# First raw-Bass version of a fused cross-attention and feed-forward layer, with hand-placed semaphores, rotating PSUM banks and double-buffered chunks

A Trainium2 kernel in raw Bass, reviewed for correctness before it was run.

## The reference

~~~python
import numpy as np
import jax
import jax.numpy as jnp
def _softmax(x, axis=-1):
    return jax.nn.softmax(x, axis=axis)
def _gelu(x):
    return jax.nn.gelu(x, approximate=True)
def _silu(x):
    return jax.nn.silu(x)
def _sigmoid(x):
    return jax.nn.sigmoid(x)
def _layernorm(x, axis=-1, eps=1e-05):
    m = jnp.mean(x, axis=axis, keepdims=True)
    v = jnp.var(x, axis=axis, keepdims=True)
    return (x - m) / jnp.sqrt(v + eps)
def _scatter_add(tgt, idx, src, axis=0):
    return tgt.at[idx].add(src)
def _segment_sum(src, seg, n):
    return jax.ops.segment_sum(src, seg, n)
kernel_name = 'mk_xattn_ffn_d1_seqx_r4_955240'
def setup_inputs(seed: int=0):
    np.random.seed(seed)
    _w = jnp.asarray
    def _rec_inputs():
        import jax
        import jax.numpy as jnp
        _rk = jax.random.key(seed)
        x = -0.0002928 + 1 * jax.random.normal(jax.random.fold_in(_rk, 1), (2, 1024, 256), jnp.float32)
        _lenS = 1024 - jax.random.randint(jax.random.fold_in(_rk, 7), (2,), 0, max(1, 1024 // 4) + 1, jnp.int32)
        _lenS2 = 77 - jax.random.randint(jax.random.fold_in(_rk, 8), (2,), 0, max(1, 77 // 4) + 1, jnp.int32)
        _ctx_1024P = jax.random.normal(jax.random.fold_in(_rk, 11), (2, 16, 256), jnp.float32)
        _ctx_1024c = jax.random.dirichlet(jax.random.fold_in(_rk, 511), 0.3 * jnp.ones((16,), jnp.float32), (2, 77))
        _ctx_1024t = jnp.einsum('bsk,bkd->bsd', _ctx_1024c, _ctx_1024P)
        _ctx_1024t = _ctx_1024t * jax.lax.rsqrt(jnp.mean(jnp.square(_ctx_1024t)) + 1e-12) * 0.953939
        ctx_1024 = -1.39393e-06 + 0.999914 * (_ctx_1024t + 0.3 * jax.random.normal(jax.random.fold_in(_rk, 611), (2, 77, 256), jnp.float32))
        _validS = jnp.arange(1024)[None, :] < _lenS[:, None]
        _validS2 = jnp.arange(77)[None, :] < _lenS2[:, None]
        _causal = jnp.tril(jnp.ones((1024, 1024), dtype=bool))
        mask_1x1xSxS2_fk0 = jnp.where(jnp.broadcast_to(_validS2[0:1, None, None, :], (1, 1, 1024, 77)), 0.0, 1.0).astype(jnp.float32)
        return (x, ctx_1024, mask_1x1xSxS2_fk0)
    x, ctx_1024, mask_1x1xSxS2_fk0 = _rec_inputs()
    def _L0_xattn_setup():
        import jax, jax.numpy as jnp
        import numpy as np
        B, T, E, H = (2, 512, 256, 16)
        key = jax.random.key(seed)
        ks = jax.random.split(key, 8)
        std = 1.0 / np.sqrt(E)
        x = jax.random.normal(ks[0], (B, T, E), dtype=jnp.float32)
        y = jax.random.normal(ks[1], (B, T, E), dtype=jnp.float32)
        mask = jnp.tril(jnp.ones((T, T), dtype=jnp.float32))[None, None]
        Wq = jax.random.normal(ks[2], (E, E), dtype=jnp.float32) * std
        Wk = jax.random.normal(ks[3], (E, E), dtype=jnp.float32) * std
        Wv = jax.random.normal(ks[4], (E, E), dtype=jnp.float32) * std
        Wo = jax.random.normal(ks[5], (E, E), dtype=jnp.float32) * std
        bq = jnp.zeros((E,), jnp.float32)
        bk = jnp.zeros((E,), jnp.float32)
        bv = jnp.zeros((E,), jnp.float32)
        bo = jnp.zeros((E,), jnp.float32)
        return {'x': x, 'y': y, 'mask': mask, 'Wq': Wq, 'bq': bq, 'Wk': Wk, 'bk': bk, 'Wv': Wv, 'bv': bv, 'Wo': Wo, 'bo': bo, 'num_heads': H}
    _L0_xattn_all = _L0_xattn_setup()
    _L0_xattn_in = {k: v for k, v in _L0_xattn_all.items() if k in ('Wq', 'bq', 'Wk', 'bk', 'Wv', 'bv', 'Wo', 'bo')}
    del _L0_xattn_all
    def _L0_ffn_setup():
        import jax, jax.numpy as jnp
        import numpy as np
        B, S, D, F, E = (2, 512, 256, 1024, 8)
        LN_EPS = 1e-05
        def _xavier(key, shape, fan_in, fan_out):
            a = np.sqrt(6.0 / (fan_in + fan_out))
            return jax.random.uniform(key, shape, jnp.float32, -a, a)
        key = jax.random.key(seed)
        ks = jax.random.split(key, 8)
        tgt = jax.random.normal(ks[0], (B, S, D), jnp.float32)
        router_w = _xavier(ks[1], (E, D), D, E)
        router_b = jnp.zeros((E,), jnp.float32)
        w1 = _xavier(ks[2], (E, D, F), D, F)
        b1 = jnp.zeros((E, F), jnp.float32)
        w2 = _xavier(ks[3], (E, F, D), F, D)
        b2 = jnp.zeros((E, D), jnp.float32)
        gamma = jnp.ones((D,), jnp.float32)
        beta = jnp.zeros((D,), jnp.float32)
        return {'tgt': tgt, 'router_w': router_w, 'router_b': router_b, 'w1': w1, 'b1': b1, 'w2': w2, 'b2': b2, 'gamma': gamma, 'beta': beta}
    _L0_ffn_all = _L0_ffn_setup()
    _L0_ffn_in = {k: v for k, v in _L0_ffn_all.items() if k in ('router_w', 'router_b', 'w1', 'b1', 'w2', 'b2', 'gamma', 'beta')}
    del _L0_ffn_all
    return {'x': x, 'ctx_1024': ctx_1024, 'mask_1x1xSxS2_fk0': mask_1x1xSxS2_fk0, 'L0_xattn_Wq': _L0_xattn_in['Wq'], 'L0_xattn_bq': _L0_xattn_in['bq'], 'L0_xattn_Wk': _L0_xattn_in['Wk'], 'L0_xattn_bk': _L0_xattn_in['bk'], 'L0_xattn_Wv': _L0_xattn_in['Wv'], 'L0_xattn_bv': _L0_xattn_in['bv'], 'L0_xattn_Wo': _L0_xattn_in['Wo'], 'L0_xattn_bo': _L0_xattn_in['bo'], 'L0_ffn_router_w': _L0_ffn_in['router_w'], 'L0_ffn_router_b': _L0_ffn_in['router_b'], 'L0_ffn_w1': _L0_ffn_in['w1'], 'L0_ffn_b1': _L0_ffn_in['b1'], 'L0_ffn_w2': _L0_ffn_in['w2'], 'L0_ffn_b2': _L0_ffn_in['b2'], 'L0_ffn_gamma': _L0_ffn_in['gamma'], 'L0_ffn_beta': _L0_ffn_in['beta']}
def reference(x, ctx_1024, mask_1x1xSxS2_fk0, L0_xattn_Wq, L0_xattn_bq, L0_xattn_Wk, L0_xattn_bk, L0_xattn_Wv, L0_xattn_bv, L0_xattn_Wo, L0_xattn_bo, L0_ffn_router_w, L0_ffn_router_b, L0_ffn_w1, L0_ffn_b1, L0_ffn_w2, L0_ffn_b2, L0_ffn_gamma, L0_ffn_beta):
    import jax
    import jax.numpy as jnp
    def _L0_xattn_ref(x, y, mask, Wq, bq, Wk, bk, Wv, bv, Wo, bo, num_heads):
        import jax, jax.numpy as jnp
        import numpy as np
        B, T, E, H = (2, 512, 256, 16)
        Bx, Tq, Emb = x.shape
        Tkv = y.shape[1]
        d = Emb // num_heads
        q = (x @ Wq + bq).reshape(Bx, Tq, num_heads, d)
        k = (y @ Wk + bk).reshape(Bx, Tkv, num_heads, d)
        v = (y @ Wv + bv).reshape(Bx, Tkv, num_heads, d)
        scale = 1.0 / np.sqrt(d).astype(np.float32)
        att = scale * jnp.einsum('bthd,bThd->bhtT', q, k)
        att = att * mask - 10000000000.0 * (1.0 - mask)
        att = jax.nn.softmax(att, axis=-1)
        out = jnp.einsum('bhtT,bThd->bthd', att, v).reshape(Bx, Tq, Emb)
        return out @ Wo + bo
    def _L0_ffn_ref(tgt, router_w, router_b, w1, b1, w2, b2, gamma, beta):
        import jax, jax.numpy as jnp
        import numpy as np
        B, S, D, F, E = (2, 512, 256, 1024, 8)
        LN_EPS = 1e-05
        def _xavier(key, shape, fan_in, fan_out):
            a = np.sqrt(6.0 / (fan_in + fan_out))
            return jax.random.uniform(key, shape, jnp.float32, -a, a)
        logits = jnp.einsum('bsd,ed->bse', tgt, router_w) + router_b
        rw = jax.nn.softmax(logits, axis=-1)
        rw = jnp.zeros_like(rw).at[..., 0].set(1.0)
        h = jax.nn.relu(jnp.einsum('bsd,edf->besf', tgt, w1) + b1[None, :, None, :])
        eo = jnp.einsum('besf,efd->besd', h, w2) + b2[None, :, None, :]
        tgt2 = jnp.einsum('besd,bse->bsd', eo, rw)
        x = tgt + tgt2
        mean = jnp.mean(x, axis=-1, keepdims=True)
        var = jnp.mean(jnp.square(x - mean), axis=-1, keepdims=True)
        return (x - mean) * jax.lax.rsqrt(var + LN_EPS) * gamma + beta
    x = x + _L0_xattn_ref(_layernorm(x, axis=-1), ctx_1024, mask_1x1xSxS2_fk0, L0_xattn_Wq, L0_xattn_bq, L0_xattn_Wk, L0_xattn_bk, L0_xattn_Wv, L0_xattn_bv, L0_xattn_Wo, L0_xattn_bo, 16)
    x = x + _L0_ffn_ref(_layernorm(x, axis=-1), L0_ffn_router_w, L0_ffn_router_b, L0_ffn_w1, L0_ffn_b1, L0_ffn_w2, L0_ffn_b2, L0_ffn_gamma, L0_ffn_beta)
    return x
_drawn_inputs = setup_inputs
def setup_inputs(seed=0):
    import zlib
    import numpy as np
    out = dict(_drawn_inputs(seed))
    spreads = {'L0_xattn_bq': (0.0, 0.414),
     'L0_xattn_bk': (0.0, 0.8),
     'L0_xattn_bv': (0.0, 0.1),
     'L0_xattn_bo': (0.0, 0.1),
     'L0_ffn_router_b': (0.0, 0.1),
     'L0_ffn_b1': (0.0, 0.1),
     'L0_ffn_b2': (0.0, 0.1),
     'L0_ffn_gamma': (1.0, 0.2),
     'L0_ffn_beta': (0.0, 0.1)}
    factors = {}
    for name, (base, spread) in spreads.items():
        noise = np.random.default_rng([zlib.crc32(name.encode()), seed]).standard_normal(out[name].shape)
        drawn = base * np.exp(spread * noise) if base else spread * noise
        out[name] = jnp.asarray(drawn.astype(out[name].dtype))
    for name, factor in factors.items():
        out[name] = (out[name] * factor).astype(out[name].dtype)
    return out
~~~

## The kernel

A first version; none has passed the check yet.

The kernel computes layer norm, cross-attention over 77 context tokens with 16 heads, a residual, a second norm, expert 0 of the feed-forward block, a final norm and a residual, over four chunks of 512 tokens. Block-diagonal K and V operands let several heads share one matmul, and the mask is accumulated into the scores as a bf16 matmul of 0 or -2^60. The feed-forward matmuls use a hi/lo float32r split with three products. Python queues record each engine's program with explicit marks, so that scores of one chunk overlap the feed-forward work of the previous one.

~~~python
from contextlib import ExitStack
import numpy as np
import concourse.bass as bass
from concourse import mybir
F32 = mybir.dt.float32
F32R = mybir.dt.float32r
BF16 = mybir.dt.bfloat16
ALU = mybir.AluOpType
ACT = mybir.ActivationFunctionType
AX_X = mybir.AxisListType.X
P = 128
E = 256
NT = 16
NC = 4
H = 16
D = 16
TK = 77
F = 1024
G = 8 * TK
EPS = 1e-5
BIG = float(2.0 ** 60)
KROWS = [128, 128, 128, 128, G - 512]
class Engine:
    def __init__(self, sem):
        self.sem, self.count, self.queue, self.seen = sem, 0, [], {}
    def wait(self, *marks):
        for sem, value in marks:
            if self.seen.get(sem.name, 0) < value:
                self.seen[sem.name] = value
                self.queue.append(lambda e, sem=sem, value=value: e.wait_ge(sem, value))
    def run(self, what):
        self.queue.append(what)
    def signal(self, what):
        self.count += 1
        self.queue.append(lambda e: what(e).then_inc(self.sem, 1))
        return (self.sem, self.count)
    def play(self, e):
        for what in self.queue:
            what(e)
class Banks:
    def __init__(self, pe, tensors):
        self.pe, self.tensors, self.at, self.read = pe, tensors, 0, [None] * len(tensors)
    def take(self):
        n = self.at % len(self.tensors)
        self.at += 1
        if self.read[n] is not None:
            self.pe.wait(self.read[n])
        return n, self.tensors[n]
    def free(self, n, mark):
        self.read[n] = mark
def build(nc, x, ctx_in, mask, Wq, bq, Wk, bk, Wv, bv, Wo, bo, w1, b1, w2, b2, gamma, beta, const, out):
    stack = ExitStack()
    with stack:
        def sb(name, shape, dt=F32):
            return stack.enter_context(nc.sbuf_tensor(name, shape, dt))
        def ps(name, shape, dt=F32):
            return stack.enter_context(nc.psum_tensor(name, shape, dt))
        def sem(name):
            return stack.enter_context(nc.semaphore(name))
        cst = sb("cst", [P, 176])
        ident = cst[:, 0:128]
        bmask = cst[:, 128:136]
        vmask = cst[:, 136:176]
        rep = sb("rep", [TK, 4 * TK])
        repb = sb("repb", [TK, 4 * TK], BF16)
        identb = sb("identb", [P, P], BF16)
        mrow = sb("mrow", [P, 8, TK])
        crow = sb("crow", [P, 8, TK], BF16)
        cT = sb("cT", [TK, 1024], BF16)
        rows = sb("rows", [14, P])
        cols = sb("cols", [P, 14])
        bq4 = sb("bq4", [P, 2])
        bo_r = sb("bo_r", [P, E])
        b2_r = sb("b2_r", [P, E])
        ga_r = sb("ga_r", [P, E])
        be_r = sb("be_r", [P, E])
        wq = sb("wq", [P, 2, E])
        wk = sb("wk", [P, 2, E])
        wv = sb("wv", [P, 2, E])
        wo = sb("wo", [P, 2, E])
        ctx = sb("ctx", [TK, 2, E])
        ctxT = sb("ctxT", [P, 2, 2, TK])
        kT = sb("kT", [P, 2, 2 * TK])
        vsb = sb("vsb", [TK, 2, E])
        Kb = sb("Kb", [P, 2, 2, G])
        Vb = sb("Vb", [P, 2, 5, E])
        w1h = sb("w1h", [P, 2048], F32R)
        w1l = sb("w1l", [P, 2048], F32R)
        w2h = sb("w2h", [P, 2048], F32R)
        w2l = sb("w2l", [P, 2048], F32R)
        xin = sb("xin", [P, NT, E])
        xn = sb("xn", [P, 4, E])
        xnT = sb("xnT", [P, 2, 512])
        qT = sb("qT", [P, 2, 2, 512])
        Pm = sb("Pm", [P, 4, 2, G])
        PT = sb("PT", [P, 3, 512])
        aT = sb("aT", [P, 2, 512])
        x1 = sb("x1", [P, 2, 4, E])
        xn2 = sb("xn2", [P, 2, 4, E])
        w1raw = xn2[:, :, :, :].rearrange("p a n e -> p (a n e)")
        w2raw = x1[:, :, :, :].rearrange("p a n e -> p (a n e)")
        x2h = sb("x2h", [P, 2, 512], F32R)
        x2l = sb("x2l", [P, 2, 512], F32R)
        hr = sb("hr", [P, 2, 512])
        hh = sb("hh", [P, 8, 512], F32R)
        hl = sb("hl", [P, 8, 512], F32R)
        yb = sb("yb", [P, 2, 2, E])
        mx = sb("mx", [P, 2, 8])
        dn = sb("dn", [P, 2, 8])
        rd = sb("rd", [P, 2, 8])
        st = sb("st", [P, 4, 6])
        mv = sb("mv", [P, 4, 2])
        ve = sb("ve", [P, 4])
        rs = sb("rs", [P, 4])
        mh = sb("mh", [P, 4])
        S = [ps("S0", [P, 2, 512]), ps("S1", [P, 2, 512])]
        W = [ps(f"W{i}", [P, 512]) for i in range(4)]
        pe = Engine(sem("pe_done"))
        dve = Engine(sem("dve_done"))
        act = Engine(sem("act_done"))
        pool = Engine(sem("pool_done"))
        sp = Engine(sem("sp_done"))
        bank = Banks(pe, W)
        def load(name, dst, src, eng=sp):
            s = sem("ld_" + name)
            eng.run(lambda e: e.dma_start(dst, src).then_inc(s, 16))
            return (s, 16)
        def wview(w):
            return w.rearrange("(k p) n -> p k n", p=P)
        def row_all(v):
            return v.partition_broadcast(P)
        x_v = x.rearrange("b (n p) e -> p (b n) e", p=P)
        o_v = out.rearrange("b (n p) e -> p (b n) e", p=P)
        ld_c = load("c", cst[:, :], const)
        ld_x = [load("x0", xin[:, 0:4, :], x_v[:, 0:4, :])]
        ld_ctx = load("ctx", ctx[:, :, :], ctx_in.rearrange("b t e -> t b e"), act)
        s_rows = sem("ld_rows")
        for r0, n, v in ((0, 2, bq), (2, 2, bk), (4, 2, bv), (6, 8, b1[0, :])):
            act.run(lambda e, r0=r0, n=n, v=v: e.dma_start(
                rows[r0:r0 + n, :], v.rearrange("(k p) -> k p", p=P)).then_inc(s_rows, 16))
        ld_rows = (s_rows, 64)
        ld_wk = load("wk", wk[:, :, :], wview(Wk), act)
        ld_wq = load("wq", wq[:, :, :], wview(Wq))
        ld_wv = load("wv", wv[:, :, :], wview(Wv), act)
        ld_m = load("m", mrow[:, :, :], mask[0, 0].rearrange("(n p) t -> p n t", p=P))
        ld_bo = load("bo", bo_r[:, :], row_all(bo))
        ld_wo = load("wo", wo[:, :, :], wview(Wo))
        ld_w1 = load("w1", w1raw.rearrange("p (k n) -> p k n", k=2), wview(w1[0]))
        ld_w2 = load("w2", w2raw.rearrange("p (k n) -> p k n", k=8), wview(w2[0]))
        ld_x.append(load("x1", xin[:, 4:8, :], x_v[:, 4:8, :]))
        ld_b2 = load("b2", b2_r[:, :], row_all(b2[0]))
        ld_ga = load("ga", ga_r[:, :], row_all(gamma))
        ld_be = load("be", be_r[:, :], row_all(beta))
        ld_x.append(load("x2", xin[:, 8:12, :], x_v[:, 8:12, :]))
        ld_x.append(load("x3", xin[:, 12:16, :], x_v[:, 12:16, :]))
        dve.wait(ld_c)
        t_idb = dve.signal(lambda e: e.tensor_copy(identb[:, :], ident))
        id77 = cst[0:TK, 0:TK].unsqueeze(1).to_broadcast([TK, 4, TK])
        t_rep = dve.signal(lambda e: e.tensor_copy(rep[:, :].rearrange("p (r t) -> p r t", t=TK), id77))
        t_repb = dve.signal(lambda e: e.tensor_copy(repb[:, :].rearrange("p (r t) -> p r t", t=TK), id77))
        t_mh = pool.signal(lambda e: e.memset(mh[:, :], -0.5))
        def rstd(marks, free_rs):
            dve.wait(*marks)
            for n in range(4):
                m = dve.signal(lambda e, n=n: e.bn_aggr(mv[:, n, :], st[:, n, :]))
            dve.wait(m)
            m = dve.signal(lambda e: e.tensor_scalar(ve[:, :], mv[:, :, 1], EPS, None, ALU.add))
            pool.wait(m, t_mh)
            return pool.signal(lambda e: e.tensor_tensor(rs[:, :], ve[:, :], mh[:, :], ALU.pow))
        t_xnT = [None] * NC
        t_qT = [None] * NC
        t_xb = [None] * NC
        t_xnc = [None] * NC
        last = {"xn_read": [], "xnT_read": [], "qT_read": {}, "stat": None, "P_read": [], "aT_read": [],
                "xb_read": {}, "x1_read": {}, "xn2_read": {}, "x2_read": [], "h_read": [], "yb_read": {},
                "ob_read": {}, "xn2b_read": {}, "x1b_read": {}, "PT_read": {}, "hr_read": {}, "S_read": {},
                "rd": {}}
        def norm1(c):
            dve.wait(ld_x[c])
            for n in range(4):
                m = dve.signal(lambda e, n=n: e.bn_stats(st[:, n, :], xin[:, 4 * c + n, :]))
            r = rstd([m], None)
            dve.wait(r, *last["xn_read"])
            for n in range(4):
                m = dve.signal(lambda e, n=n: e.tensor_scalar(
                    xn[:, n, :], xin[:, 4 * c + n, :], mv[:, n, 0:1], rs[:, n:n + 1], ALU.subtract, ALU.mult))
            t_xnc[c] = [m]
            pe.wait(m, ld_c)
            for k in range(2):
                b, t = bank.take()
                for n in range(4):
                    f = lambda e, n=n, t=t, k=k: e.transpose(t[:, n * 128:(n + 1) * 128], xn[:, n, k * 128:(k + 1) * 128], ident)
                    m = pe.signal(f) if n == 3 else pe.run(f)
                act.wait(m, *last["xnT_read"])
                a = act.signal(lambda e, t=t, k=k: e.copy(xnT[:, k, :], t[:, :]))
                bank.free(b, a)
            last["xn_read"] = [m]
            t_xnT[c] = a
        def xbias(c):
            pool.wait(ld_bo, *t_xnc[c])
            for n in range(4):
                t_xb[c] = pool.signal(lambda e, n=n: e.tensor_tensor(xin[:, 4 * c + n, :], xin[:, 4 * c + n, :], bo_r[:, :], ALU.add))
        def qproj(c):
            pe.wait(t_xnT[c], ld_wq)
            for m_ in range(2):
                b, t = bank.take()
                pe.run(lambda e, t=t, m_=m_: e.matmul(t[:, :], wq[:, 0, m_ * 128:(m_ + 1) * 128], xnT[:, 0, :], start=True, stop=False))
                m = pe.signal(lambda e, t=t, m_=m_: e.matmul(t[:, :], wq[:, 1, m_ * 128:(m_ + 1) * 128], xnT[:, 1, :], start=False, stop=True))
                act.wait(m, t_bq4, *last["qT_read"].get(c % 2, []))
                a = act.signal(lambda e, t=t, m_=m_: e.activation(qT[:, c % 2, m_, :], t[:, :], ACT.Identity, bias=bq4[:, m_:m_ + 1], scale=0.25))
                bank.free(b, a)
            last["xnT_read"] = [m]
            t_qT[c] = a
        pe.wait(ld_rows, ld_c)
        b, t = bank.take()
        m = pe.signal(lambda e, t=t: e.transpose(t[:, 0:14], rows[:, :], cst[0:14, 0:14]))
        dve.wait(m)
        t_cols = dve.signal(lambda e, t=t: e.tensor_copy(cols[:, :], t[:, 0:14]))
        bank.free(b, t_cols)
        dve.wait(t_cols)
        t_bq4 = dve.signal(lambda e: e.tensor_scalar(bq4[:, :], cols[:, 0:2], 0.25, None, ALU.mult))
        norm1(0)
        qproj(0)
        xbias(0)
        pe.wait(ld_ctx)
        b, t = bank.take()
        for bb in range(2):
            for k in range(2):
                m = pe.signal(lambda e, t=t, bb=bb, k=k: e.transpose(
                    t[:, (2 * k + bb) * TK:(2 * k + bb + 1) * TK], ctx[:, bb, k * 128:(k + 1) * 128], cst[0:TK, 0:TK]))
        act.wait(m)
        t_ctxT = act.signal(lambda e, t=t: e.copy(ctxT[:, :, :, :].rearrange("p k b t -> p (k b t)"), t[:, 0:4 * TK]))
        bank.free(b, t_ctxT)
        pe.wait(t_ctxT, ld_wk)
        t_Kb = {}
        for g in range(2):
            b, t = bank.take()
            for k in range(2):
                f = lambda e, t=t, g=g, k=k: e.matmul(
                    t[:, 0:2 * TK], wk[:, k, g * 128:(g + 1) * 128], ctxT[:, k, :, :].rearrange("p b t -> p (b t)"),
                    start=(k == 0), stop=(k == 1))
                m = pe.signal(f) if k else pe.run(f)
            act.wait(m, t_cols)
            a = act.signal(lambda e, t=t, g=g: e.activation(kT[:, g, :], t[:, 0:2 * TK], ACT.Identity, bias=cols[:, 2 + g:3 + g]))
            bank.free(b, a)
            dve.wait(a)
            for bb in range(2):
                t_Kb[bb, g] = dve.signal(lambda e, g=g, bb=bb: e.tensor_tensor(
                    Kb[:, bb, g, :].rearrange("p (h t) -> p h t", t=TK),
                    kT[:, g, bb * TK:(bb + 1) * TK].unsqueeze(1).to_broadcast([P, 8, TK]),
                    bmask.unsqueeze(2).to_broadcast([P, 8, TK]), ALU.mult))
        dve.wait(ld_m)
        m = dve.signal(lambda e: e.tensor_scalar(crow[:, :, :], mrow[:, :, :], 1.0, BIG, ALU.subtract, ALU.mult))
        pe.wait(m, t_idb)
        b, t = bank.take()
        tb = t[:, :].bitcast(BF16)
        for n in range(8):
            f = lambda e, tb=tb, n=n: e.transpose(tb[0:TK, n * 128:(n + 1) * 128], crow[:, n, :], identb[:, :])
            m = pe.signal(f) if n == 7 else pe.run(f)
        dve.wait(m)
        t_cT = dve.signal(lambda e, tb=tb: e.tensor_copy(cT[:, :], tb[0:TK, :]))
        bank.free(b, t_cT)
        def values():
            pe.wait(t_ctxT, ld_wv)
            marks = []
            for bb in range(2):
                b, t = bank.take()
                for k in range(2):
                    f = lambda e, t=t, bb=bb, k=k: e.matmul(t[0:TK, 0:E], ctxT[:, k, bb, :], wv[:, k, :], start=(k == 0), stop=(k == 1))
                    m = pe.signal(f) if k else pe.run(f)
                act.wait(m)
                a = act.signal(lambda e, t=t, bb=bb: e.copy(vsb[:, bb, :], t[0:TK, 0:E]))
                bank.free(b, a)
                marks.append(a)
            for bb in range(2):
                for j in range(5):
                    pe.wait(marks[bb], t_rep)
                    b, t = bank.take()
                    o = 128 * j % TK
                    m = pe.signal(lambda e, t=t, bb=bb, o=o: e.matmul(t[:, 0:E], rep[:, o:o + 128], vsb[:, bb, :], start=True, stop=True))
                    dve.wait(m)
                    a = dve.signal(lambda e, t=t, bb=bb, j=j: e.tensor_tensor(
                        Vb[:, bb, j, :].rearrange("p (g h d) -> p g h d", g=2, d=D),
                        t[:, 0:E].rearrange("p (g h d) -> p g h d", g=2, d=D),
                        vmask[:, 8 * j:8 * j + 8].unsqueeze(1).unsqueeze(3).to_broadcast([P, 2, 8, D]), ALU.mult))
                    bank.free(b, a)
            return a
        def split(raw, hi, lo, loaded):
            act.wait(loaded)
            a = act.signal(lambda e: e.copy(hi[:, :], raw))
            pool.wait(a)
            return pool.signal(lambda e: e.tensor_tensor(lo[:, :], raw, hi[:, :].bitcast(F32), ALU.subtract))
        t_P = {}
        units = [0]
        def scores(i, g):
            c, n, bb = i // 4, i % 4, i // 8
            u = units[0] % 2
            units[0] += 1
            s = S[u]
            pe.wait(t_qT[c], t_Kb[bb, g], t_cT, t_repb, *last["S_read"].get(u, []))
            for h in range(2):
                pe.run(lambda e, h=h: e.matmul(s[:, h, 0:4 * TK], qT[:, c % 2, g, n * 128:(n + 1) * 128],
                                               Kb[:, bb, g, h * 4 * TK:(h + 1) * 4 * TK], start=True, stop=False))
            q0 = (i % 8) * 128
            for h in range(2):
                f = lambda e, h=h: e.matmul(s[:, h, 0:4 * TK], cT[:, q0:q0 + 128], repb[:, :], start=False, stop=True)
                m = pe.signal(f) if h else pe.run(f)
            last["qT_read"][c % 2] = [m]
            sv = s[:, :, 0:4 * TK].rearrange("p b (h t) -> p b h t", t=TK)
            pm = Pm[:, n, g, :]
            p3 = pm.rearrange("p (h t) -> p h t", t=TK)
            dve.wait(m)
            m = dve.signal(lambda e: e.tensor_reduce(mx[:, u, :].rearrange("p (b h) -> p b h", b=2), sv, AX_X, ALU.max))
            dve.wait(m, *last["P_read"])
            m = dve.signal(lambda e: e.tensor_tensor(
                pm.rearrange("p (b h t) -> p b h t", b=2, t=TK), sv,
                mx[:, u, :].rearrange("p (b h) -> p b h", b=2).unsqueeze(3).to_broadcast([P, 2, 4, TK]), ALU.subtract))
            last["S_read"][u] = [m]
            act.wait(m)
            a = act.signal(lambda e: e.activation(pm, pm, ACT.Exp))
            def rest():
                dve.wait(a)
                m = dve.signal(lambda e: e.tensor_reduce(dn[:, u, :], p3, AX_X, ALU.add))
                dve.wait(m, *last["rd"].get(u, []))
                m = dve.signal(lambda e: e.reciprocal(rd[:, u, :], dn[:, u, :]))
                pool.wait(m)
                t_P[i, g] = pool.signal(lambda e: e.tensor_tensor(p3, p3, rd[:, u, :].unsqueeze(2).to_broadcast([P, 8, TK]), ALU.mult))
                last["rd"][u] = [t_P[i, g]]
            return rest
        t_aT = {}
        def values_sum(c):
            bb = c // 2
            pts = [0]
            for g in range(2):
                acc_b, acc = bank.take()
                pend = []
                def pv(j, slot, a, g=g, acc=acc):
                    pe.wait(a, t_Vb)
                    m = pe.signal(lambda e: e.matmul(acc[:, :], Vb[0:KROWS[j], bb, j, g * 128:(g + 1) * 128],
                                                     PT[0:KROWS[j], slot, :], start=(j == 0), stop=(j == 4)))
                    last["PT_read"][slot] = [m]
                    return m
                for j in range(5):
                    r = KROWS[j]
                    b, t = bank.take() if j != 4 or True else None
                    for n in range(4):
                        pe.wait(t_P[4 * c + n, g])
                        f = lambda e, n=n, t=t, r=r, j=j, g=g: e.transpose(t[0:r, n * 128:(n + 1) * 128], Pm[:, n, g, j * 128:j * 128 + r], ident)
                        m = pe.signal(f) if n == 3 else pe.run(f)
                    slot = pts[0] % 3
                    pts[0] += 1
                    act.wait(m, *last["PT_read"].get(slot, []))
                    a = act.signal(lambda e, t=t, r=r, slot=slot: e.copy(PT[0:r, slot, :], t[0:r, :]))
                    bank.free(b, a)
                    pend.append((j, slot, a))
                    if len(pend) > 1:
                        pv(*pend.pop(0))
                    if bank.at % 4 == acc_b:
                        bank.at += 1
                last_t = m
                mm = pv(*pend.pop(0))
                act.wait(mm, *last["aT_read"])
                a = act.signal(lambda e, g=g, acc=acc: e.activation(aT[:, g, :], acc[:, :], ACT.Identity, bias=cols[:, 4 + g:5 + g]))
                bank.free(acc_b, a)
            last["P_read"] = [last_t]
            t_aT[c] = a
        t_x2 = {}
        def out_norm2(c):
            pe.wait(t_aT[c], ld_wo)
            for h in range(2):
                b, t = bank.take()
                for n in range(2):
                    q = (2 * h + n) * 128
                    for k in range(2):
                        f = lambda e, t=t, n=n, q=q, k=k: e.matmul(t[:, n * E:(n + 1) * E], aT[:, k, q:q + 128], wo[:, k, :],
                                                                   start=(k == 0), stop=(k == 1))
                        m = pe.signal(f) if n and k else pe.run(f)
                dve.wait(m, t_xb[c], t_w2, *last["x1_read"].get(c % 2, []))
                d = dve.signal(lambda e, t=t, h=h: e.tensor_tensor(
                    x1[:, c % 2, 2 * h:2 * h + 2, :].rearrange("p n e -> p (n e)"), t[:, :],
                    xin[:, 4 * c + 2 * h:4 * c + 2 * h + 2, :].rearrange("p n e -> p (n e)"), ALU.add))
                bank.free(b, d)
                dve.wait(d)
                for n in range(2):
                    s = dve.signal(lambda e, h=h, n=n: e.bn_stats(st[:, 2 * h + n, :], x1[:, c % 2, 2 * h + n, :]))
            last["aT_read"] = [m]
            r = rstd([s], None)
            dve.wait(r, t_w1, *last["xn2_read"].get(c % 2, []))
            for n in range(4):
                m = dve.signal(lambda e, n=n: e.tensor_scalar(xn2[:, c % 2, n, :], x1[:, c % 2, n, :], mv[:, n, 0:1], rs[:, n:n + 1], ALU.subtract, ALU.mult))
            pe.wait(m)
            t_n2 = m
            for k in range(2):
                b, t = bank.take()
                for n in range(4):
                    f = lambda e, n=n, t=t, k=k: e.transpose(t[:, n * 128:(n + 1) * 128], xn2[:, c % 2, n, k * 128:(k + 1) * 128], ident)
                    m = pe.signal(f) if n == 3 else pe.run(f)
                act.wait(m, *last["x2_read"])
                a = act.signal(lambda e, t=t, k=k: e.copy(x2h[:, k, :], t[:, :]))
                dve.wait(a)
                d = dve.signal(lambda e, t=t, k=k: e.tensor_tensor(x2l[:, k, :], t[:, :], x2h[:, k, :].bitcast(F32), ALU.subtract))
                bank.free(b, d)
            t_x2[c] = d
            pool.wait(t_n2, m, ld_b2, ld_be)
            for n in range(4):
                pool.run(lambda e, n=n: e.tensor_tensor(xn2[:, c % 2, n, :], xn2[:, c % 2, n, :], b2_r[:, :], ALU.add))
                p = pool.signal(lambda e, n=n: e.tensor_tensor(x1[:, c % 2, n, :], x1[:, c % 2, n, :], be_r[:, :], ALU.add))
            t_x1b[c] = p
        t_x1b = {}
        t_h = {}
        def ffn1(c, f_):
            pe.wait(t_x2[c], t_w1)
            b, t = bank.take()
            n = 0
            for k in range(2):
                o = k * F + f_ * 128
                for w, y in ((w1h, x2h), (w1h, x2l), (w1l, x2h)):
                    f = lambda e, w=w, y=y, n=n, o=o, k=k, t=t: e.matmul(t[:, :], w[:, o:o + 128], y[:, k, :], start=(n == 0), stop=(n == 5))
                    m = pe.signal(f) if n == 5 else pe.run(f)
                    n += 1
            if f_ == 7:
                last["x2_read"] = [m]
            r = f_ % 2
            act.wait(m, *last["hr_read"].get(r, []))
            a = act.signal(lambda e, t=t, r=r: e.activation(hr[:, r, :], t[:, :], ACT.Relu, bias=cols[:, 6 + f_:7 + f_]))
            bank.free(b, a)
            dve.wait(a, *last["h_read"])
            d = dve.signal(lambda e, r=r: e.tensor_copy(hh[:, f_, :], hr[:, r, :]))
            dve.wait(d)
            d = dve.signal(lambda e, r=r: e.tensor_tensor(hl[:, f_, :], hr[:, r, :], hh[:, f_, :].bitcast(F32), ALU.subtract))
            last["hr_read"][r] = [d]
            t_h[c] = d
        s_out = sem("stored")
        stores = [0]
        def ffn2(c, h):
            pe.wait(t_h[c], t_w2)
            b, t = bank.take()
            for n in range(2):
                q = (2 * h + n) * 128
                cnt = 0
                for f_ in range(8):
                    for y, w in ((hh, w2h), (hh, w2l), (hl, w2h)):
                        f = lambda e, y=y, w=w, f_=f_, q=q, n=n, cnt=cnt, t=t: e.matmul(
                            t[:, n * E:(n + 1) * E], y[:, f_, q:q + 128], w[:, f_ * E:(f_ + 1) * E], start=(cnt == 0), stop=(cnt == 23))
                        m = pe.signal(f) if n and cnt == 23 else pe.run(f)
                        cnt += 1
            if h == 1:
                last["h_read"] = [m]
            u = h
            def rest():
                dve.wait(m, t_x1b[c], *last["ob_read"].get(u, []))
                d = dve.signal(lambda e: e.tensor_tensor(
                    yb[:, u, :, :].rearrange("p n e -> p (n e)"), t[:, :],
                    xn2[:, c % 2, 2 * h:2 * h + 2, :].rearrange("p n e -> p (n e)"), ALU.add))
                bank.free(b, d)
                last["xn2_read"][c % 2] = [d]
                dve.wait(d)
                for n in range(2):
                    s = dve.signal(lambda e, n=n: e.bn_stats(st[:, n, :], yb[:, u, n, :]))
                dve.wait(s)
                for n in range(2):
                    s = dve.signal(lambda e, n=n: e.bn_aggr(mv[:, n, :], st[:, n, :]))
                dve.wait(s)
                s = dve.signal(lambda e: e.tensor_scalar(ve[:, 0:2], mv[:, 0:2, 1], EPS, None, ALU.add))
                pool.wait(s, t_mh)
                s = pool.signal(lambda e: e.tensor_tensor(rs[:, 0:2], ve[:, 0:2], mh[:, 0:2], ALU.pow))
                dve.wait(s)
                for n in range(2):
                    s = dve.signal(lambda e, n=n: e.tensor_scalar(yb[:, u, n, :], yb[:, u, n, :], mv[:, n, 0:1], rs[:, n:n + 1], ALU.subtract, ALU.mult))
                dve.wait(s, ld_ga)
                gb = ga_r[:, :].unsqueeze(1).to_broadcast([P, 2, E])
                s = dve.signal(lambda e: e.tensor_tensor(yb[:, u, :, :], yb[:, u, :, :], gb, ALU.mult))
                dve.wait(s)
                s = dve.signal(lambda e: e.tensor_tensor(yb[:, u, :, :], yb[:, u, :, :], x1[:, c % 2, 2 * h:2 * h + 2, :], ALU.add))
                last["x1_read"][c % 2] = [s]
                sp.wait(s)
                n0 = 4 * c + 2 * h
                sp.run(lambda e: e.dma_start(o_v[:, n0:n0 + 2, :], yb[:, u, :, :]).then_inc(s_out, 16))
                stores[0] += 1
                last["ob_read"][u] = [(s_out, 16 * stores[0])]
            rest()
        t_w1 = t_w2 = None
        for c in range(NC):
            pend = None
            for n in range(4):
                for g in range(2):
                    r = scores(4 * c + n, g)
                    if pend:
                        pend()
                    pend = r
                    if c:
                        ffn1(c - 1, 2 * n + g)
                if c == 0 and n == 0:
                    t_Vb = values()
                if c == 0 and n == 1:
                    t_w1 = split(w1raw, w1h, w1l, ld_w1)
            pend()
            if c == 0:
                t_w2 = split(w2raw, w2h, w2l, ld_w2)
            if c + 1 < NC:
                norm1(c + 1)
                qproj(c + 1)
                xbias(c + 1)
            if c:
                ffn2(c - 1, 0)
                ffn2(c - 1, 1)
            values_sum(c)
            out_norm2(c)
        for f_ in range(8):
            ffn1(NC - 1, f_)
        ffn2(NC - 1, 0)
        ffn2(NC - 1, 1)
        sp.wait((s_out, 16 * stores[0]))
        block = stack.enter_context(nc.Block())
        block.sync(sp.play)
        block.scalar(act.play)
        block.vector(dve.play)
        block.gpsimd(pool.play)
        block.tensor(pe.play)
_INS = ["x", "ctx_1024", "mask_1x1xSxS2_fk0", "L0_xattn_Wq", "L0_xattn_bq", "L0_xattn_Wk", "L0_xattn_bk",
        "L0_xattn_Wv", "L0_xattn_bv", "L0_xattn_Wo", "L0_xattn_bo", "L0_ffn_w1", "L0_ffn_b1", "L0_ffn_w2",
        "L0_ffn_b2", "L0_ffn_gamma", "L0_ffn_beta"]
def _constants():
    c = np.zeros((128, 176), np.float32)
    p = np.arange(128)
    c[p, p] = 1.0
    c[p, 128 + p // 16] = 1.0
    for j in range(5):
        h = (128 * j + p) // 77
        ok = h < 8
        c[p[ok], 136 + 8 * j + h[ok]] = 1.0
    return c
def kernel(**inputs):
    import numpy as _np
    import concourse.bacc as _bacc
    from concourse import mybir as _mybir
    from concourse.bass_utils import run_bass_kernel_spmd as _run
    nc = _bacc.Bacc("TRN2", target_bir_lowering=False, num_devices=1)
    arrays, args = {}, []
    for name in _INS + ["const"]:
        a = _constants() if name == "const" else _np.ascontiguousarray(inputs[name])
        arrays[f"in_{name}_dram"] = a
        args.append(nc.dram_tensor(f"in_{name}_dram", a.shape, _mybir.dt.from_np(a.dtype), kind="ExternalInput").ap())
    out = nc.dram_tensor("out_0_dram", (2, 1024, 256), F32, kind="ExternalOutput").ap()
    build(nc, *args, out)
    r = _run(nc, [arrays], core_ids=[0])
    return r.results[0]["out_0_dram"]
~~~

## The check

The check is the build for the chip, then a run in the instruction-level simulator with its race detector on. The run must end, and the outputs must be finite and agree with the reference within bounds. The ways it can end:

A. it passes
B. a data race: two accesses to the same memory (SBUF, PSUM or DRAM) that nothing orders, a PSUM bank conflict among them
C. a semaphore race: a wait that different increments can meet, or an increment or clear that is not ordered with a wait and can change what the wait sees
D. deadlock or hang: instructions wait on each other for ever, whether the build finds the cycle, the simulator stops, or the run times out
E. NaN or inf turns up in an output or on the way
F. wrong values: finite, but they differ from the reference by more than the check allows
G. a read of memory that was never written or still holds another tile's data, or an access out of bounds
H. the build refuses the kernel: no space, an operand or instruction that the hardware rules do not allow, or a check of the builder such as low-precision accumulation
I. the chip stops the program with an error

## The review, before the run

**Deadlock.** `Engine.wait` only takes marks that have already been created, so the recording order is a valid execution order for all five queues. No cycle is possible. All lambdas bind their loop variables or use function locals.

**Space.** Summing the SBUF tensors gives about 209,460 bytes per partition, against about 212,990 usable. It fits with roughly 3.5 KB to spare. PSUM is S0 and S1 at two banks each plus four W banks, eight in all.

**PSUM banks.**
- `Banks.take` makes PE wait for the last reader.
- In `values_sum` the accumulator stays open over five transposes. `if bank.at % 4 == acc_b: bank.at += 1` skips it: with acc_b = 0 the transposes use 1, 2, 3, 1, 2.
- S banks are guarded by `S_read`, the DVE subtract.
- In `out_norm2`, ACT and DVE read one bank, but DVE waits for `a` first.
- Two groups in one bank (`ffn2`, `out_norm2`) run one after the other, so the second start does not hurt the first.

**SBUF reuse.**
- `Pm` waits on `P_read`, the last PE transpose.
- `PT` has three slots, and `pv` trails by one, so the previous reader is recorded before a slot returns.
- `qT`, `x1` and `xn2` alternate on `c % 2`, and their last readers are recorded one iteration earlier.
- `w1raw` and `w2raw` alias `xn2` and `x1`; DVE waits for `t_w1` and `t_w2` before overwriting them.
- `xin` is changed by Pool only after `t_xnc`, and read again after `t_xb`.
- `hh` and `hl` wait on `h_read`; `x2h` and `x2l` wait on `x2_read`.
- Same-engine DVE read-after-write pairs have an explicit own-semaphore wait. Statistics `st`, `mv`, `ve`, `rs` are covered the same way.

**Layout and numerics.**
- Row 128j+p of `Vb` has t = (128j+p) % 77 through `rep[:, o:o + 128]`, with o+128 at most 204 of 308 columns. The last block has 104 rows, matching `KROWS`.
- The value bias is added after the softmax sum, which is valid.
- -2^60 absorbs the score, so a fully masked row becomes uniform, as the reference gives.
- The final sum is LN(xn2 + b2 + ffn)·gamma + (x1 + beta), as required.
- No unwritten bytes are read.

**Load semaphores.** Every load has its own semaphore, except `s_rows`. That one takes four DMAs and is waited on at 64, the full total, so no subset can meet it.

**Store semaphore: least trust.** All eight stores increment `s_out`, and the slot guard is `last["ob_read"][u] = [(s_out, 16 * stores[0])]`.
- Chunk 0 issues store 1 from `yb[:, 0]` and store 2 from `yb[:, 1]`. SP waits only for the DVE result before each one, never for the earlier store.
- In chunk 1, h = 0, DVE waits for `s_out >= 16` before overwriting `yb[:, 0]`. Both stores may be in flight, and store 2 alone, or parts of both, can supply the 16.
- For h = 1 the wait is 32 while store 3 may also be running. The pattern repeats at 48, 64, 80 and 96.
- The final `sp.wait` at 128 is sound because it needs all eight.

The Trainium skill's page "DMA: Bandwidth & Descriptors" says that completion is not FIFO per issuing engine, and asks for one semaphore per in-flight slot. Issuing both stores from SP therefore does not decide which increment meets the wait. In real time the stores have long finished, so the values would be right, but a detector that works on ordering need not accept that. If it does treat one queue as ordered, the kernel most likely passes. The same place could instead be reported as a data race on `yb`.

**Smaller doubts.** Pool `ALU.pow` in `tensor_tensor`, the float32r outputs from Pool, and the unsignalled `pool.run` on `xn2`, which relies on in-order Pool completion before the following signal.

Chances: A 24%, B 8%, C 55%, D 1%, E 1%, F 3%, G 1%, H 6%, I 1%.

Forecast: C

## The result

The version failed with a semaphore race.

~~~text
SemaphoreRace: DVE (I-841) waits for semaphore $123 stored >= 16, which can be met by SP (I-67) (incremented it to 16) and also by SP (I-69) (incremented it to 32): on hardware the wait may pass after either.
~~~

## The repair

A later version passed the same check. Against the failing version:

~~~diff
--- before.py
+++ after.py
@@ -430,8 +430,8 @@
             d = dve.signal(lambda e, r=r: e.tensor_tensor(hl[:, f_, :], hr[:, r, :], hh[:, f_, :].bitcast(F32), ALU.subtract))
             last["hr_read"][r] = [d]
             t_h[c] = d
-        s_out = sem("stored")
-        stores = [0]
+        s_out = [sem("stored0"), sem("stored1")]
+        stores = [0, 0]
         def ffn2(c, h):
             pe.wait(t_h[c], t_w2)
             b, t = bank.take()
@@ -475,9 +475,9 @@
                 last["x1_read"][c % 2] = [s]
                 sp.wait(s)
                 n0 = 4 * c + 2 * h
-                sp.run(lambda e: e.dma_start(o_v[:, n0:n0 + 2, :], yb[:, u, :, :]).then_inc(s_out, 16))
-                stores[0] += 1
-                last["ob_read"][u] = [(s_out, 16 * stores[0])]
+                sp.run(lambda e: e.dma_start(o_v[:, n0:n0 + 2, :], yb[:, u, :, :]).then_inc(s_out[u], 16))
+                stores[u] += 1
+                last["ob_read"][u] = [(s_out[u], 16 * stores[u])]
             rest()
         t_w1 = t_w2 = None
         for c in range(NC):
@@ -510,7 +510,7 @@
             ffn1(NC - 1, f_)
         ffn2(NC - 1, 0)
         ffn2(NC - 1, 1)
-        sp.wait((s_out, 16 * stores[0]))
+        sp.wait(*((s_out[u], 16 * stores[u]) for u in range(2)))
         block = stack.enter_context(nc.Block())
         block.sync(sp.play)
         block.scalar(act.play)
~~~

## Why

**The fault.** All output stores shared one semaphore, `s_out = sem("stored")`, while `yb` has two slots whose stores can be in flight together. The guard on a slot was a running total over both slots:

- `sp.run(lambda e: e.dma_start(o_v[:, n0:n0 + 2, :], yb[:, u, :, :]).then_inc(s_out, 16))`
- `last["ob_read"][u] = [(s_out, 16 * stores[0])]`

**How the message comes about.** `ffn2(0, 0)` issues the first store, from slot 0, and records the mark 16. `ffn2(0, 1)` issues the second, from slot 1, and records 32. Before each store SP waits only through `sp.wait(s)`, which is a DVE mark. Nothing makes the second store wait for the first to complete.

`ffn2(1, 0)` then reuses slot 0, and `dve.wait(m, t_x1b[c], *last["ob_read"].get(u, []))` becomes `stored >= 16`. It is the only DVE wait at 16 on this semaphore. The intended increment is the first store's. The second store was issued without waiting for it, and DVE had already produced the second store's data before reaching this wait. So increments of the second store can count towards 16 while the first still reads `yb[:, 0]`.

The tool says exactly this: the wait "can be met by SP (I-67) (incremented it to 16) and also by SP (I-69) (incremented it to 32)". By those totals, I-67 is the first store and I-69 the second.

The other slot guards have the same weakness. At the wait for 32 in `ffn2(1, 1)`, the third store may have been issued, so increments of the third could count towards 32 with the second unfinished. The later guards wait at 48, 64, 80 and 96. The tool reported only the first wait, so whether it would flag the rest is not run.

**The repair.** Each slot gets its own semaphore and its own count: `s_out = [sem("stored0"), sem("stored1")]`, `stores = [0, 0]`, and the increment and mark both go by `u`. Now only slot 0's stores raise `stored0`.

The next store on that semaphore uses data that DVE writes after the wait. At the time of the wait for 16 on `stored0`, only one store can have raised it. At the waits for 32 and 48 only two and three can have, and each wait needs all of them; the same holds for `stored1`. Every wait therefore has one possible set of increments, which cures the fault rather than hiding it.

The distinct names matter too, because `Engine.wait` keys `seen` by `sem.name`. The last hunk is needed for completeness: each slot has four stores, so `sp.wait(*((s_out[u], 16 * stores[u]) for u in range(2)))` waits for 64 on each, in place of 128 on one. No line of the diff is unrelated to the fault.

**Not settled.** No run shows a damaged output value, and the failing run does not show what the check would have said of the values. The later version passed the same check, so no other fault that it detects remained.

## On a chip

It could do harm: DVE might overwrite `yb[:, 0]` while the first store still reads it, putting wrong rows in the output. The Trainium skill's page "DMA: Bandwidth & Descriptors" describes two in-flight DMAs on one semaphore letting a wait pass early, with stale data measured on trn2 in another program. By its account of ordering, an early pass here would come from parts of both stores, since both spread over the same 16 engines and an increment lands after every earlier write of its engine. For this kernel no chip run is shown, and the code places a chunk's value sums, second norm and first feed-forward matmuls between a store and the reuse of its slot, so harm would need a very late store.

## The review in hindsight

The review was right on letter and place. The deciding step was to compare what SP waits for with what the guard assumes: "SP waits only for the DVE result before each one, never for the earlier store", followed by the count that "store 2 alone, or parts of both, can supply the 16". The tool named that same wait and those same two stores.

One sentence claims more than it checked: "In real time the stores have long finished, so the values would be right". No durations were worked out there, and no run shows the values. The claim did not affect the forecast. The reservation about one queue counting as ordered was closed by the tool, which accepted no order from both stores being issued by SP.

## What to carry to other kernels

When several buffer slots are stored by DMAs that can be in flight together, give each slot its own completion semaphore and count. A running total over all slots does not say which DMA has finished, even when one engine issues them all in order. For each intermediate wait, list every increment that nothing orders after the wait. If a different subset can reach the value, the wait is ambiguous, while a wait for the grand total is not.
